# A change to a kernel

A Trainium2 kernel in Tile for eight cores. Each change is traced through the code before it is run; then its result is given, and at the end why.

## The inputs

From the reference program:

~~~python
kernel_name = 'mk_flamingo_gated_d1_seqx_r4_a30753'
~~~

The reference program's inputs, by name, type and shape, before any split over the cores:

~~~text
x: bfloat16 [32, 256, 256]
ctx_1024: bfloat16 [32, 256, 256]
g_xattn: bfloat16 [1]
g_ffn: bfloat16 [1]
L0_xattn_Wq: bfloat16 [256, 1024]
L0_xattn_Wkv: bfloat16 [256, 2048]
L0_xattn_Wout: bfloat16 [1024, 256]
L0_xattn_bout: bfloat16 [256]
L0_ffn_ln1_g: bfloat16 [256]
L0_ffn_ln1_b: bfloat16 [256]
L0_ffn_w1: bfloat16 [1024, 256]
L0_ffn_b1: bfloat16 [1024]
L0_ffn_ln2_g: bfloat16 [1024]
L0_ffn_ln2_b: bfloat16 [1024]
L0_ffn_w2: bfloat16 [256, 1024]
L0_ffn_b2: bfloat16 [256]
~~~

## The kernel

This version passes the check below. Lines that stand in the diff are not repeated here, as marked.

~~~python
import ml_dtypes
import numpy as np
from concourse import mybir
F32 = mybir.dt.float32
BF16 = mybir.dt.bfloat16
FP16 = mybir.dt.float16
AF = mybir.ActivationFunctionType
OP = mybir.AluOpType
AX = mybir.AxisListType
ET = mybir.EngineType
P = 128
D = 256
H = 1024
NT = 8
G = 2
NG = NT // G
MAGIC = 1536.0
LN_EPS = 1e-5
FLOOR = 1e-5
# ... lines 20 to 25 stand in the diff
    ident_bf = nc.inline_tensor(np.eye(P, dtype=ml_dtypes.bfloat16), name="ident_bf")
    ident_hf = nc.inline_tensor(np.eye(P, dtype=np.float16), name="ident_hf")
    x_v = ins["x"][:, :, :].rearrange("b s d -> (b s) d").rearrange("(p j) d -> p j d", p=P)
    c_v = ins["ctx_1024"][:, :, :].rearrange("b s d -> (b s) d").rearrange("(p j) d -> p j d", p=P)
    out_v = (
        out[:, :, :]
        .rearrange("b s d -> (b s) d")
        .rearrange("(r p j) d -> p r (j d)", r=8, p=P)
# ... lines 34 to 42 stand in the diff
        tc.psum_pool(name="psQ", bufs=1) as psQ,
        tc.psum_pool(name="psO", bufs=1) as psO,
    ):
        idb = const.tile([P, P], BF16, name="idb")
        idh = const.tile([P, P], FP16, name="idh")
        wv = const.tile([P, 2, H], BF16, name="wv")
        wo = const.tile([P, 8, D], BF16, name="wo")
        w1 = const.tile([P, 8 * D], BF16, name="w1")
        w2 = const.tile([P, 2 * H], BF16, name="w2")
        xs = [const.tile([P, G * D], BF16, name=f"xs{g}") for g in range(NG)]
# ... lines 53 to 59 stand in the diff
        g1b = const.tile([P, G * D], BF16, name="g1b")
        l1b = const.tile([P, G * D], BF16, name="l1b")
        g2b = const.tile([P, H], BF16, name="g2b")
        l2b = const.tile([P, H], BF16, name="l2b")
        gates = const.tile([P, 2], BF16, name="gates")
        def bcast(k):
# ... lines 66 to 301 stand in the diff
~~~

## The check

Each version is built for the chip and then run in the instruction-level simulator with its race detector on. The run must end, and the outputs must be finite and agree with the reference within bounds. A version can fail by a data race, a semaphore race, a deadlock, NaN or inf, wrong values, a read of memory that it has not written, or a refusal by the build. The simulator fills memory that was never written with NaN and refuses most reads of bytes that still belong to an earlier tile. Tile gives a tile its slot at its first write; tiles of one tag take their slots in the order in which the code first writes them, while other ready work may be reordered; a deadlock over slots is found when the kernel is built.

## Change 1, to the kernel above

~~~diff
--- before.py
+++ after.py
@@ -20,6 +20,68 @@
 def input_shard_spec():
     cores = ("core_a", "core_b", "hbm")
     return {"x": (cores, None, None), "ctx_1024": (cores, None, None)}
+R = dict(
+    gx=3.0, gf=6.0, bo=6.0, b2=10.0, wv0=3.9, wv1=4.6, wo=6.2, w1=8.4, idh=8.0, w2=13.5, b1=12.0, g1=11.0, g2=14.5, l2=15.5,
+    cs0=6.6, xs0=8.9, cs1=10.0, xs1=10.5, cs2=14.5, xs2=15.0, cs3=15.5, xs3=16.0,
+)
+class Graph:
+    def __init__(self):
+        self.ops = []
+        self.by = {}
+    def op(self, name, eng, cost, deps, fn, alloc=None, free=None, ready=0.0, due=None):
+        o = dict(name=name, eng=eng, cost=cost, deps=list(deps), fn=fn, alloc=alloc, free=free, ready=ready, due=due)
+        self.ops.append(o)
+        self.by[name] = o
+    def order(self, slots, lat=0.17):
+        succ = {o["name"]: [] for o in self.ops}
+        for o in self.ops:
+            for d in o["deps"]:
+                succ[d].append(o)
+        late = {}
+        def latest(o):
+            if o["name"] not in late:
+                ends = [latest(s) - lat for s in succ[o["name"]]]
+                if o["due"] is not None:
+                    ends.append(o["due"])
+                late[o["name"]] = min(ends, default=1e6) - o["cost"]
+            return late[o["name"]]
+        for o in self.ops:
+            latest(o)
+        clock = {}
+        done = {}
+        have = {k: [0.0] * n for k, n in slots.items()}
+        left = list(self.ops)
+        seq = []
+        while left:
+            best = None
+            for o in left:
+                if any(d not in done for d in o["deps"]):
+                    continue
+                if o["alloc"] and not have[o["alloc"]]:
+                    continue
+                t = max([o["ready"], clock.get(o["eng"], 0.0)] + [done[d] + lat for d in o["deps"]])
+                if o["alloc"]:
+                    t = max(t, min(have[o["alloc"]]) + lat)
+                key = (t, late[o["name"]])
+                if best is None or key < best[0]:
+                    best = (key, o, t)
+            start = best[2]
+            rival = [
+                o for o in left
+                if o["eng"] == best[1]["eng"]
+            ]
+            o = best[1]
+            if o["alloc"]:
+                have[o["alloc"]].remove(min(have[o["alloc"]]))
+            end = start + o["cost"]
+            clock[o["eng"]] = end
+            done[o["name"]] = end
+            if o["free"]:
+                have[o["free"]].append(end)
+            left.remove(o)
+            seq.append((start, o))
+        seq.sort(key=lambda p: p[0])
+        return seq
 def kernel(tc, ins, outs):
     nc = tc.nc
     out = outs[0]
@@ -34,9 +96,9 @@
     )
     with (
         tc.sbuf_pool(name="const", bufs=1) as const,
-        tc.sbuf_pool(name="work", bufs=3) as work,
+        tc.sbuf_pool(name="work", bufs=4) as work,
         tc.sbuf_pool(name="xst", bufs=4) as xst,
-        tc.sbuf_pool(name="small", bufs=6) as small,
+        tc.sbuf_pool(name="small", bufs=8) as small,
         tc.psum_pool(name="psU", bufs=2) as psU,
         tc.psum_pool(name="psY", bufs=1) as psY,
         tc.psum_pool(name="psX", bufs=1) as psX,
@@ -53,7 +115,7 @@
         cs = [const.tile([P, G * D], BF16, name=f"cs{g}") for g in range(NG)]
         b1row = const.tile([1, H], BF16, name="b1row")
         borow = const.tile([1, D], BF16, name="borow")
-        bog = const.tile([1, G * D], BF16, name="bog")
+        bog = const.tile([1, D], BF16, name="bog")
         ones1 = const.tile([1, P], BF16, name="ones1")
         onesf = const.tile([P, P], F32, name="onesf")
         b2b = const.tile([P, D], BF16, name="b2b")
@@ -66,236 +128,315 @@
             return ins[k][:].partition_broadcast(P)
         def half(v, g):
             return v[:, g * G : (g + 1) * G, :].rearrange("p j d -> p (j d)")
+        zero = const.tile([P, 512], BF16, name="zero")
+        nc.vector.memset(zero[:], 0.0)
         nc.scalar.preload_act_table(AF.Gelu)
-        nc.sync.dma_start(idb[:], ident_bf[:])
+        wv_v = ins["L0_xattn_Wkv"][:, H : 2 * H].rearrange("(k p) f -> p k f", p=P)
+        wo_v = ins["L0_xattn_Wout"][:, :].rearrange("(k p) f -> p k f", p=P)
+        nc.sync.dma_start(wv[:, :, 0:512], wv_v[:, :, 0:512])
+        nc.scalar.dma_start(idb[:], ident_bf[:])
+        nc.sync.dma_start(wv[:, :, 512:H], wv_v[:, :, 512:H])
         nc.scalar.dma_start(gates[:, 0:1], bcast("g_xattn"))
-        nc.sync.dma_start(wv[:], ins["L0_xattn_Wkv"][:, H : 2 * H].rearrange("(k p) f -> p k f", p=P))
-        nc.scalar.dma_start(wo[:], ins["L0_xattn_Wout"][:, :].rearrange("(k p) f -> p k f", p=P))
+        nc.sync.dma_start(wo[:, 0:4, :], wo_v[:, 0:4, :])
+        nc.scalar.dma_start(wo[:, 4:8, :], wo_v[:, 4:8, :])
         nc.sync.dma_start(cs[0][:], half(c_v, 0))
+        nc.scalar.dma_start(w1[:].rearrange("p (k f) -> p k f", k=8), ins["L0_ffn_w1"][:, :].rearrange("(k p) f -> p k f", p=P))
+        nc.gpsimd.dma_start(borow[:], ins["L0_xattn_bout"][:].partition_broadcast(1))
         nc.sync.dma_start(xs[0][:], half(x_v, 0))
-        nc.gpsimd.dma_start(borow[:], ins["L0_xattn_bout"][:].partition_broadcast(1))
         nc.gpsimd.dma_start(idh[:], ident_hf[:])
-        nc.sync.dma_start(w1[:].rearrange("p (k f) -> p k f", k=8), ins["L0_ffn_w1"][:, :].rearrange("(k p) f -> p k f", p=P))
         for i in range(G):
             nc.gpsimd.dma_start(g1b[:, i * D : (i + 1) * D], bcast("L0_ffn_ln1_g"))
             nc.gpsimd.dma_start(l1b[:, i * D : (i + 1) * D], bcast("L0_ffn_ln1_b"))
-        nc.gpsimd.dma_start(b1row[:], ins["L0_ffn_b1"][:].partition_broadcast(1))
         nc.sync.dma_start(cs[1][:], half(c_v, 1))
         nc.sync.dma_start(xs[1][:], half(x_v, 1))
         nc.gpsimd.dma_start(gates[:, 1:2], bcast("g_ffn"))
         nc.gpsimd.dma_start(b2b[:], bcast("L0_ffn_b2"))
+        nc.gpsimd.dma_start(b1row[:], ins["L0_ffn_b1"][:].partition_broadcast(1))
+        nc.sync.dma_start(w2[:].rearrange("p (k f) -> p k f", k=2), ins["L0_ffn_w2"][:, :].rearrange("(k p) f -> p k f", p=P))
         nc.gpsimd.dma_start(g2b[:], bcast("L0_ffn_ln2_g"))
         nc.gpsimd.dma_start(l2b[:], bcast("L0_ffn_ln2_b"))
-        nc.sync.dma_start(w2[:].rearrange("p (k f) -> p k f", k=2), ins["L0_ffn_w2"][:, :].rearrange("(k p) f -> p k f", p=P))
         for g in range(2, NG):
             nc.sync.dma_start(cs[g][:], half(c_v, g))
             nc.sync.dma_start(xs[g][:], half(x_v, g))
         nc.vector.memset(ones1[:], 1.0)
         nc.vector.memset(onesf[:], 1.0)
+        onesb = const.tile([P, P], BF16, name="onesb")
+        nc.vector.memset(onesb[:], 1.0)
         mhalf = const.tile([P, G], F32, name="mhalf")
         nc.vector.memset(mhalf[:], -0.5)
+        epst = const.tile([P, 1], F32, name="epst")
+        nc.vector.memset(epst[:], LN_EPS)
         tgx = const.tile([P, 1], F32, name="tgx")
-        nc.scalar.activation(tgx[:], gates[:, 0:1], AF.Tanh)
+        tgf = const.tile([P, 1], F32, name="tgf")
+        b2g = const.tile([P, G * D], F32, name="b2g")
         wvT = const.tile([P, 8, D], BF16, name="wvT")
+        M = const.tile([P, 2, D], BF16, name="M")
+        w1T = const.tile([P, 2, H], BF16, name="w1T")
+        w2T = const.tile([P, 8, D], BF16, name="w2T")
+        sc2 = const.tile([P, 1], F32, name="sc2")
+        gr = Graph()
+        op = gr.op
+        V, A, G_, T_ = nc.vector, nc.scalar, nc.gpsimd, nc.tensor
+        st8 = {}
+        def sm(name, w=1):
+            return const.tile([P, w], F32, name=name)
+        def warm():
+            pw = psU.tile([P, 512], F32, tag="U")
+            for _ in range(9):
+                nc.tensor.matmul(pw[:], zero[:, 0:P], zero[:], start=True, stop=True)
+        op("warm", "PE", 3.9, [], warm, alloc="U", free="U")
+        op("tgx", "ACT", 0.1, [], lambda: A.activation(tgx[:], gates[:, 0:1], AF.Tanh), ready=R["gx"])
+        op("tgf", "ACT", 0.1, [], lambda: A.activation(tgf[:], gates[:, 1:2], AF.Tanh), ready=R["gf"])
+        op("bog", "ACT", 0.25, ["tgx"], lambda: A.activation(bog[:], borow[:], AF.Copy, scale=tgx[0:1, :]), ready=R["bo"])
+        for i in range(G):
+            op(f"b2g{i}", "POOL", 0.45, ["tgf"], lambda i=i: G_.tensor_scalar(b2g[:, i * D : (i + 1) * D], b2b[:], tgf[:], 1.0, OP.mult, OP.mult), ready=R["b2"])
         for h in range(2):
-            pt = (psX if h == 0 else psQ).tile([P, 4, D], BF16, tag="T")
-            for i in range(4):
-                for c in range(2):
-                    n = h * 4 + i
-                    nc.tensor.transpose(pt[:, i, c * P : (c + 1) * P], wv[:, c, n * P : (n + 1) * P], idb[:])
-            nc.vector.tensor_copy(wvT[:, h * 4 : h * 4 + 4, :], pt[:])
-        M = const.tile([P, 2, D], BF16, name="M")
-        for c in range(2):
-            pm = psO.tile([P, D], F32, tag="O")
-            for n in range(8):
-                nc.tensor.matmul(pm[:], wvT[:, n, c * P : (c + 1) * P], wo[:, n, :], start=(n == 0), stop=(n == 7))
-            nc.scalar.activation(M[:, c, :], pm[:], AF.Copy, scale=tgx[:])
-        for i in range(G):
-            nc.scalar.activation(bog[:, i * D : (i + 1) * D], borow[:], AF.Copy, scale=tgx[0:1, :])
-        def absmean(w, name):
-            scr = work.tile([P, 2048], BF16, tag="wscr")
-            tot = const.tile([P, 1], F32, name=name + "tot")
-            nc.scalar.activation(scr[:], w[:], AF.Abs, accum_out=tot[:])
-            ps = psO.tile([P, 1], F32, tag="O")
-            nc.tensor.matmul(ps[:], onesf[:], tot[:], start=True, stop=True)
-            mean = const.tile([P, 1], F32, name=name + "mean")
-            nc.vector.tensor_scalar(mean[:], ps[:], 1.0 / (D * H), FLOOR, OP.mult, OP.max)
-            inv = const.tile([P, 1], F32, name=name + "inv")
-            nc.vector.reciprocal(inv[:], mean[:])
-            return mean, inv
-        def ternary(eng, w, inv, name):
-            q = const.tile([P, 2048], FP16, name=name + "q")
-            eng.tensor_scalar(q[:], w[:], inv[:], MAGIC, OP.mult, OP.add)
-            q2 = const.tile([P, 2048], FP16, name=name + "q2")
-            eng.tensor_scalar(q2[:], q[:], MAGIC + 1.0, MAGIC - 1.0, OP.min, OP.max)
-            return q2
-        xT = {}
-        xbs = {}
-        us = {}
-        def xstage(g):
-            pct = psX.tile([P, G, 2, P], BF16, tag="T")
-            for i in range(G):
-                for c in range(2):
-                    nc.tensor.transpose(pct[:, i, c, :], cs[g][:, i * D + c * P : i * D + (c + 1) * P], idb[:])
-            ctT = xst.tile([P, G, 2, P], BF16, tag="ctT")
-            nc.scalar.copy(ctT[:], pct[:])
-            py = psY.tile([P, G * D], F32, tag="Y")
-            for i in range(G):
-                sl = slice(i * D, (i + 1) * D)
-                nc.tensor.matmul(py[:, sl], idb[:], xs[g][:, sl], start=True, stop=False)
-                nc.tensor.matmul(py[:, sl], ones1[:], bog[:, sl], start=False, stop=False)
-                for c in range(2):
-                    nc.tensor.matmul(py[:, sl], ctT[:, i, c, :], M[:, c, :], start=False, stop=(c == 1))
-            st = small.tile([P, G, 6], F32, tag="st")
-            mv = small.tile([P, G, 2], F32, tag="mv")
-            for i in range(G):
-                nc.vector.bn_stats(st[:, i, :], py[:, i * D : (i + 1) * D])
-            for i in range(G):
-                nc.vector.bn_aggr(mv[:, i, :], st[:, i, :])
-            vv = small.tile([P, G], F32, tag="vv")
-            nc.vector.tensor_scalar(vv[:], mv[:, :, 1], 1.0 + LN_EPS, LN_EPS * LN_EPS, OP.mult, OP.add)
-            rr = small.tile([P, G], F32, tag="rr")
-            nc.gpsimd.tensor_tensor(rr[:], vv[:], mhalf[:], OP.pow)
-            xb = xst.tile([P, G * D], F32, tag="xb")
-            nc.vector.tensor_tensor(xb[:], py[:], b2g[:], OP.add)
-            nmr = small.tile([P, G], F32, tag="nmr")
-            nc.vector.scalar_tensor_tensor(nmr[:], mv[:, :, 0], -1.0, rr[:], OP.mult, OP.mult)
-            z = xst.tile([P, G * D], BF16, tag="z")
-            for i in range(G):
-                sl = slice(i * D, (i + 1) * D)
-                nc.scalar.activation(z[:, sl], py[:, sl], AF.Identity, bias=nmr[:, i : i + 1], scale=rr[:, i : i + 1])
-            z2 = xst.tile([P, G * D], BF16, tag="z2")
-            h1 = xst.tile([P, G, D], BF16, tag="h1")
-            nc.vector.tensor_tensor(z2[:], z[:], g1b[:], OP.mult)
-            nc.vector.tensor_tensor(h1[:].rearrange("p a b -> p (a b)"), z2[:], l1b[:], OP.add)
-            am = small.tile([P, G], F32, tag="am")
-            nc.vector.tensor_reduce(am[:], h1[:], AX.X, OP.max, apply_absolute_value=True)
-            amc = small.tile([P, G], F32, tag="amc")
-            nc.vector.tensor_scalar(amc[:], am[:], FLOOR, 1.0 / 127.0, OP.max, OP.mult)
-            s1 = small.tile([P, G], F32, tag="s1")
-            nc.vector.reciprocal(s1[:], amc[:])
-            stp = small.tile([P, G], F32, tag="stp")
-            nc.vector.tensor_scalar(stp[:], amc[:], mw1[:], None, OP.mult)
-            q1 = xst.tile([P, G, D], FP16, tag="q1")
-            hd = xst.tile([P, G, D], BF16, tag="hd")
-            for i in range(G):
-                nc.gpsimd.tensor_scalar(q1[:, i, :], h1[:, i, :], s1[:, i : i + 1], MAGIC, OP.mult, OP.add)
-                nc.gpsimd.tensor_scalar(hd[:, i, :], q1[:, i, :], -MAGIC, stp[:, i : i + 1], OP.add, OP.mult)
-            pht = psX.tile([P, G, 2, P], BF16, tag="T")
-            for i in range(G):
-                for c in range(2):
-                    nc.tensor.transpose(pht[:, i, c, :], hd[:, i, c * P : (c + 1) * P], idb[:])
-            hT = xst.tile([P, G, 2, P], BF16, tag="hT")
-            nc.scalar.copy(hT[:], pht[:])
-            xT[g] = hT
-            xbs[g] = xb
-        def main_a(j):
-            g, i = divmod(j, G)
-            hT = xT[g]
-            pu = psU.tile([P, H], F32, tag="U")
-            for f in range(2):
-                sl = slice(f * 512, (f + 1) * 512)
-                nc.tensor.matmul(pu[:, sl], ones1[:], b1row[:, sl], start=True, stop=False)
-                for c in range(2):
-                    nc.tensor.matmul(pu[:, sl], hT[:, i, c, :], w1T[:, c, sl], start=False, stop=(c == 1))
-            u = work.tile([P, H], BF16, tag="u")
-            su = small.tile([P, 2], F32, tag="su")
-            nc.scalar.activation(u[:], pu[:], AF.Gelu, accum_out=su[:, 0:1])
-            scr = work.tile([P, H], BF16, tag="scr")
-            nc.scalar.activation(scr[:], u[:], AF.Square, scale=1.0 / 32.0, accum_out=su[:, 1:2])
-            nm2 = small.tile([P, 1], F32, tag="nm2")
-            nc.vector.scalar_tensor_tensor(nm2[:], su[:, 0:1], -1.0 / (H * H), su[:, 0:1], OP.mult, OP.mult)
-            var = small.tile([P, 1], F32, tag="var")
-            nc.vector.tensor_scalar(var[:], nm2[:], su[:, 1:2], 0.0, OP.add, OP.max)
-            vae = small.tile([P, 1], F32, tag="vae")
-            nc.vector.tensor_scalar(vae[:], var[:], LN_EPS, None, OP.add)
-            r2 = small.tile([P, 1], F32, tag="r2")
-            nc.gpsimd.tensor_tensor(r2[:], vae[:], mhalf[:, 0:1], OP.pow)
-            me = small.tile([P, 1], F32, tag="me")
-            nc.vector.tensor_scalar(me[:], su[:, 0:1], 1.0 / H, None, OP.mult)
-            t = work.tile([P, H], BF16, tag="t")
-            nc.vector.tensor_scalar(t[:], u[:], me[:], r2[:], OP.subtract, OP.mult)
-            a = work.tile([P, H], BF16, tag="a")
-            nc.gpsimd.tensor_tensor(a[:], t[:], g2b[:], OP.mult)
-            c2 = work.tile([P, H], BF16, tag="c2")
-            nc.vector.tensor_tensor(c2[:], a[:], l2b[:], OP.add)
-            am2 = small.tile([P, 1], F32, tag="am2")
-            nc.vector.tensor_reduce(am2[:], c2[:], AX.X, OP.max, apply_absolute_value=True)
-            ac2 = small.tile([P, 1], F32, tag="ac2")
-            nc.vector.tensor_scalar(ac2[:], am2[:], FLOOR, 1.0 / 127.0, OP.max, OP.mult)
-            s2 = small.tile([P, 1], F32, tag="s2")
-            nc.vector.reciprocal(s2[:], ac2[:])
-            dq = small.tile([P, 1], F32, tag="dq")
-            nc.gpsimd.tensor_scalar(dq[:], ac2[:], sc2[:], 1.0, OP.mult, OP.mult)
-            q2 = work.tile([P, H], FP16, tag="q2")
-            nc.vector.tensor_scalar(q2[:], c2[:], s2[:], MAGIC, OP.mult, OP.add)
-            us[j] = (q2, dq)
-        def main_b(j):
-            g, i = divmod(j, G)
-            q2, dq = us.pop(j)
-            pq = psQ.tile([P, H], FP16, tag="T")
-            for n in range(8):
-                nc.tensor.transpose(pq[:, n * P : (n + 1) * P], q2[:, n * P : (n + 1) * P], idh[:])
-            qT = work.tile([P, H], BF16, tag="qT")
-            nc.scalar.activation(qT[:], pq[:], AF.Copy, bias=-MAGIC)
-            po = psO.tile([P, D], F32, tag="O")
-            for n in range(8):
-                nc.tensor.matmul(po[:], qT[:, n * P : (n + 1) * P], w2T[:, n, :], start=(n == 0), stop=(n == 7))
-            nc.vector.scalar_tensor_tensor(mine[j][:], po[:], dq[:], xbs[g][:, i * D : (i + 1) * D], OP.mult, OP.add)
-        mine = [const.tile([P, D], BF16, name=f"mine{j}") for j in range(NT)]
-        every = [const.tile([P, 8, D], BF16, name=f"every{j}") for j in range(NT)]
-        with tc.collective(
-            replica_groups=[list(range(8))], shared_outs=[e[:] for e in every], sems=NT
-        ) as cc:
-            mw1, inv1 = absmean(w1, "w1")
-            w1q = ternary(nc.vector, w1, inv1, "w1")
-            w1T = const.tile([P, 2, H], BF16, name="w1T")
-            for c in range(2):
-                pt = psQ.tile([P, H], FP16, tag="T")
-                for n in range(8):
-                    nc.tensor.transpose(pt[:, n * P : (n + 1) * P], w1q[:, n * D + c * P : n * D + (c + 1) * P], idh[:])
-                nc.vector.tensor_scalar(w1T[:, c, :], pt[:], -MAGIC, None, OP.add)
-            tgf = const.tile([P, 1], F32, name="tgf")
-            nc.scalar.activation(tgf[:], gates[:, 1:2], AF.Tanh)
-            b2g = const.tile([P, G * D], F32, name="b2g")
-            for i in range(G):
-                nc.gpsimd.tensor_scalar(b2g[:, i * D : (i + 1) * D], b2b[:], tgf[:], 1.0, OP.mult, OP.mult)
-            xstage(0)
-            xstage(1)
-            mw2, inv2 = absmean(w2, "w2")
-            w2q = ternary(nc.gpsimd, w2, inv2, "w2")
-            w2T = const.tile([P, 8, D], BF16, name="w2T")
-            for h in range(2):
-                pt = psQ.tile([P, 4, D], FP16, tag="T")
+            def wv_t(h=h):
+                pt = st8["wvp", h] = psU.tile([P, 4, D], BF16, tag="U", name="pt")
                 for i in range(4):
                     for c in range(2):
                         n = h * 4 + i
-                        nc.tensor.transpose(pt[:, i, c * P : (c + 1) * P], w2q[:, c * H + n * P : c * H + (n + 1) * P], idh[:])
-                nc.scalar.activation(w2T[:, h * 4 : h * 4 + 4, :], pt[:], AF.Copy, bias=-MAGIC)
-            sc2 = const.tile([P, 1], F32, name="sc2")
-            nc.vector.tensor_scalar(sc2[:], mw2[:], tgf[:], None, OP.mult)
-            main_a(0)
-            main_a(1)
-            xstage(2)
-            main_a(2)
-            main_b(0)
-            main_a(3)
-            main_b(1)
-            xstage(3)
-            main_a(4)
-            main_b(2)
-            main_a(5)
-            main_b(3)
-            main_a(6)
-            main_b(4)
-            main_a(7)
-            main_b(5)
-            main_b(6)
-            main_b(7)
+                        T_.transpose(pt[:, i, c * P : (c + 1) * P], wv[:, c, n * P : (n + 1) * P], idb[:])
+            def wv_e(h=h):
+                if h == 0:
+                    V.tensor_copy(wvT[:, 0:4, :], st8["wvp", h][:])
+                else:
+                    A.copy(wvT[:, 4:8, :], st8["wvp", h][:])
+            op(f"wvt{h}", "PE", 0.6, ["warm"], wv_t, alloc="U", ready=R[f"wv{h}"])
+            op(f"wve{h}", "DVE" if h == 0 else "ACT", 0.6 if h == 0 else 0.92, [f"wvt{h}"], wv_e, free="U")
+        for h in range(2):
+            for c in range(2):
+                def pm(h=h, c=c):
+                    if h == 0:
+                        st8["pm", c] = (psO if c == 0 else psY).tile([P, D], F32, tag="O" if c == 0 else "Y", name="pm")
+                    for n in range(h * 4, h * 4 + 4):
+                        T_.matmul(st8["pm", c][:], wvT[:, n, c * P : (c + 1) * P], wo[:, n, :], start=(n == 0), stop=(n == 7))
+                op(f"pm{h}{c}", "PE", 0.5, [f"wve{h}"] + ([f"pm0{c}"] if h else []), pm, alloc=("O" if c == 0 else "Y") if h == 0 else None, ready=R["wo"])
+        for c in range(2):
+            def mev(c=c):
+                if c == 0:
+                    A.activation(M[:, c, :], st8["pm", c][:], AF.Copy, scale=tgx[:])
+                else:
+                    V.tensor_scalar(M[:, c, :], st8["pm", c][:], tgx[:], None, OP.mult)
+            op(f"M{c}", "ACT" if c == 0 else "DVE", 0.4, [f"pm1{c}", "tgx"], mev, free="O" if c == 0 else "Y")
+        def weight(w, src, rdy, dstT):
+            tot = sm(w + "tot", 2)
+            mean = sm(w + "mean")
+            inv = sm(w + "inv")
+            q = const.tile([P, 2048], FP16, name=w + "q")
+            q2 = const.tile([P, 2048], FP16, name=w + "q2")
+            if w == "w1":
+                def aa():
+                    scr = work.tile([P, H], BF16, tag="scr", name="scr")
+                    A.activation(scr[:], src[:, 0:H], AF.Abs, accum_out=tot[:, 0:1])
+                op(w + "a0", "ACT", 1.04, [], aa, ready=rdy)
+                op(w + "a1", "DVE", 1.14, [], lambda: V.tensor_reduce(tot[:, 1:2], src[:, H:], AX.X, OP.add, apply_absolute_value=True), ready=rdy)
+                def msum():
+                    ps = st8[w + "ps"] = psO.tile([P, 1], F32, tag="O", name="ps")
+                    T_.matmul(ps[:], onesf[:], tot[:, 0:1], start=True, stop=False)
+                    T_.matmul(ps[:], onesf[:], tot[:, 1:2], start=False, stop=True)
+                op(w + "s", "PE", 0.7, [w + "a0", w + "a1"], msum, alloc="O")
+                op(w + "mean", "DVE", 0.07, [w + "s"], lambda: V.tensor_scalar(mean[:], st8[w + "ps"][:], 1.0 / (D * H), FLOOR, OP.mult, OP.max), free="O")
+            else:
+                ab = const.tile([P, 2048], BF16, name=w + "ab")
+                def a0():
+                    V.tensor_scalar(ab[:].bitcast(mybir.dt.uint16), src[:].bitcast(mybir.dt.uint16), 0x7FFF, None, OP.bitwise_and)
+                def msum():
+                    ps = st8[w + "ps"] = psQ.tile([P, 512], F32, tag="T", name="ps")
+                    for k in range(4):
+                        T_.matmul(ps[:], onesb[:], ab[:, k * 512 : (k + 1) * 512], start=(k == 0), stop=(k == 3))
+                op(w + "a", "DVE", 0.62, [], a0, ready=rdy)
+                op(w + "s", "PE", 0.9, [w + "a"], msum, alloc="Q")
+                op(w + "r", "DVE", 0.65, [w + "s"], lambda: V.tensor_reduce(tot[:, 0:1], st8[w + "ps"][:], AX.X, OP.add), free="Q")
+                op(w + "mean", "DVE", 0.07, [w + "r"], lambda: V.tensor_scalar(mean[:], tot[:, 0:1], 1.0 / (D * H), FLOOR, OP.mult, OP.max))
+            op(w + "inv", "DVE", 0.07, [w + "mean"], lambda: V.reciprocal(inv[:], mean[:]))
+            for f in range(2):
+                sl = slice(f * H, (f + 1) * H)
+                on_pool = w == "w2"
+                op(f"{w}q{f}", "POOL" if on_pool else "DVE", 0.95 if on_pool else 0.4, [w + "inv"],
+                   lambda sl=sl, e=(G_ if on_pool else V): e.tensor_scalar(q[:, sl], src[:, sl], inv[:], MAGIC, OP.mult, OP.add))
+                op(f"{w}c{f}", "DVE", 0.34, [f"{w}q{f}"], lambda sl=sl: V.tensor_scalar(q2[:, sl], q[:, sl], MAGIC + 1.0, MAGIC - 1.0, OP.min, OP.max))
+            return mean, q2
+        mw1, w1q = weight("w1", w1, R["w1"], w1T)
+        for f in range(2):
+            def w1t(f=f):
+                if f == 0:
+                    st8["w1p"] = psU.tile([P, 2, H], FP16, tag="U", name="w1p")
+                for n in range(f * 4, f * 4 + 4):
+                    for c in range(2):
+                        T_.transpose(st8["w1p"][:, c, n * P : (n + 1) * P], w1q[:, n * D + c * P : n * D + (c + 1) * P], idh[:])
+            op(f"w1t{f}", "PE", 0.6, [f"w1c{f}"] + (["w1t0"] if f else []), w1t, alloc="U" if f == 0 else None, ready=R["idh"])
+        op("w1e0", "DVE", 0.6, ["w1t1"], lambda: V.tensor_scalar(w1T[:, 0, :], st8["w1p"][:, 0, :], -MAGIC, None, OP.add))
+        op("w1e1", "ACT", 0.92, ["w1t1", "w1e0"], lambda: A.activation(w1T[:, 1, :], st8["w1p"][:, 1, :], AF.Copy, bias=-MAGIC), free="U")
+        gr.by["w1e1"]["deps"].remove("w1e0")
+        mw2, w2q = weight("w2", w2, R["w2"], w2T)
+        op("sc2", "DVE", 0.13, ["w2mean", "tgf"], lambda: V.tensor_scalar(sc2[:], mw2[:], tgf[:], None, OP.mult))
+        for h in range(2):
+            def w2t(h=h):
+                pt = st8["w2p", h] = psQ.tile([P, 4, D], FP16, tag="T", name="w2p")
+                for i in range(4):
+                    for c in range(2):
+                        n = h * 4 + i
+                        T_.transpose(pt[:, i, c * P : (c + 1) * P], w2q[:, c * H + n * P : c * H + (n + 1) * P], idh[:])
+            def w2e(h=h):
+                V.tensor_scalar(w2T[:, 4 * h : 4 * h + 4, :], st8["w2p", h][:], -MAGIC, None, OP.add)
+            op(f"w2t{h}", "PE", 0.6, ["w2c0", "w2c1"], w2t, alloc="Q")
+            op(f"w2e{h}", "DVE", 0.6, [f"w2t{h}"], w2e, free="Q")
+        for g in range(NG):
+            def tiles(g=g):
+                d = {}
+                for nm, dt in (("ctT", BF16), ("z", BF16), ("z2", BF16), ("h1", BF16), ("q1", FP16), ("hd", BF16), ("hT", BF16)):
+                    d[nm] = const.tile([P, G * D], dt, name=f"{nm}{g}")
+                d["xb"] = const.tile([P, G * D], F32, name=f"xb{g}")
+                d["st"] = const.tile([P, G, 6], F32, name=f"st{g}")
+                d["mv"] = const.tile([P, G, 2], F32, name=f"mv{g}")
+                for nm in ("vv", "rr", "nmr", "am", "amc", "s1", "stp"):
+                    d[nm] = sm(f"{nm}{g}", G)
+                return d
+            d = st8["x", g] = tiles()
+            def ctp(g=g, d=d):
+                p = d["pct"] = psX.tile([P, G * D], BF16, tag="T", name="pct")
+                for k in range(2 * G):
+                    T_.transpose(p[:, k * P : (k + 1) * P], cs[g][:, k * P : (k + 1) * P], idb[:])
+            def py(g=g, d=d):
+                p = d["py"] = psY.tile([P, G * D], F32, tag="Y", name="py")
+                for i in range(G):
+                    sl = slice(i * D, (i + 1) * D)
+                    T_.matmul(p[:, sl], idb[:], xs[g][:, sl], start=True, stop=False)
+                    T_.matmul(p[:, sl], ones1[:], bog[:], start=False, stop=False)
+                    for c in range(2):
+                        T_.matmul(p[:, sl], d["ctT"][:, i * D + c * P : i * D + (c + 1) * P], M[:, c, :], start=False, stop=(c == 1))
+            def bn(i, d=d):
+                V.bn_stats(d["st"][:, i, :], d["py"][:, i * D : (i + 1) * D])
+            def ag(i, d=d):
+                V.bn_aggr(d["mv"][:, i, :], d["st"][:, i, :])
+            op(f"ctp{g}", "PE", 0.3, [], ctp, alloc="X", ready=R[f"cs{g}"])
+            op(f"ctT{g}", "ACT", 0.5, [f"ctp{g}"], lambda d=d: A.copy(d["ctT"][:], d["pct"][:]), free="X")
+            op(f"py{g}", "PE", 1.1, [f"ctT{g}", "M0", "M1", "bog"], py, alloc="Y", ready=R[f"xs{g}"])
+            for i in range(G):
+                op(f"bn{g}{i}", "DVE", 0.33, [f"py{g}"], lambda i=i, f=bn: f(i))
+            for i in range(G):
+                op(f"ag{g}{i}", "DVE", 0.08, [f"bn{g}{i}"], lambda i=i, f=ag: f(i))
+            op(f"vv{g}", "DVE", 0.08, [f"ag{g}0", f"ag{g}1"], lambda d=d: V.tensor_scalar(d["vv"][:], d["mv"][:, :, 1], 1.0 + LN_EPS, LN_EPS * LN_EPS, OP.mult, OP.add))
+            op(f"rr{g}", "POOL", 0.66, [f"vv{g}"], lambda d=d: G_.tensor_tensor(d["rr"][:], d["vv"][:], mhalf[:], OP.pow))
+            op(f"nmr{g}", "DVE", 0.08, [f"rr{g}"], lambda d=d: V.scalar_tensor_tensor(d["nmr"][:], d["mv"][:, :, 0], -1.0, d["rr"][:], OP.mult, OP.mult))
+            for i in range(G):
+                op(f"z{g}{i}", "ACT", 0.45, [f"nmr{g}"], lambda i=i, d=d: A.activation(
+                    d["z"][:, i * D : (i + 1) * D], d["py"][:, i * D : (i + 1) * D], AF.Identity,
+                    bias=d["nmr"][:, i : i + 1], scale=d["rr"][:, i : i + 1]))
+            op(f"xb{g}", "DVE", 0.62, [f"py{g}", "b2g0", "b2g1"], lambda d=d: V.tensor_tensor(d["xb"][:], d["py"][:], b2g[:], OP.add))
+            op(f"yf{g}", "NONE", 0.0, [f"z{g}0", f"z{g}1", f"xb{g}"], lambda: None, free="Y")
+            op(f"z2{g}", "DVE", 0.34, [f"z{g}0", f"z{g}1"], lambda d=d: V.tensor_tensor(d["z2"][:], d["z"][:], g1b[:], OP.mult), ready=R["g1"])
+            op(f"h1{g}", "DVE", 0.34, [f"z2{g}"], lambda d=d: V.tensor_tensor(d["h1"][:], d["z2"][:], l1b[:], OP.add))
+            op(f"am{g}", "DVE", 0.6, [f"h1{g}"], lambda d=d: V.tensor_reduce(d["am"][:], d["h1"][:].rearrange("p (a b) -> p a b", a=G), AX.X, OP.max, apply_absolute_value=True))
+            op(f"amc{g}", "DVE", 0.07, [f"am{g}"], lambda d=d: V.tensor_scalar(d["amc"][:], d["am"][:], FLOOR, 1.0 / 127.0, OP.max, OP.mult))
+            op(f"s1{g}", "DVE", 0.08, [f"amc{g}"], lambda d=d: V.reciprocal(d["s1"][:], d["amc"][:]))
+            op(f"stp{g}", "DVE", 0.13, [f"amc{g}", "w1mean"], lambda d=d: V.tensor_scalar(d["stp"][:], d["amc"][:], mw1[:], None, OP.mult))
+            e, en, ec = (V, "DVE", 0.2) if g == 0 else (G_, "POOL", 0.48)
+            for i in range(G):
+                sl = slice(i * D, (i + 1) * D)
+                op(f"q1{g}{i}", en, ec, [f"s1{g}"], lambda i=i, sl=sl, d=d, e=e: e.tensor_scalar(d["q1"][:, sl], d["h1"][:, sl], d["s1"][:, i : i + 1], MAGIC, OP.mult, OP.add))
+                op(f"hd{g}{i}", en, ec, [f"q1{g}{i}", f"stp{g}"], lambda i=i, sl=sl, d=d, e=e: e.tensor_scalar(d["hd"][:, sl], d["q1"][:, sl], -MAGIC, d["stp"][:, i : i + 1], OP.add, OP.mult))
+            def htp(g=g, d=d):
+                p = d["pht"] = psX.tile([P, G * D], BF16, tag="T", name="pht")
+                for k in range(2 * G):
+                    T_.transpose(p[:, k * P : (k + 1) * P], d["hd"][:, k * P : (k + 1) * P], idb[:])
+            op(f"htp{g}", "PE", 0.3, [f"hd{g}0", f"hd{g}1"], htp, alloc="X")
+            op(f"hT{g}", "ACT", 0.5, [f"htp{g}"], lambda d=d: A.copy(d["hT"][:], d["pht"][:]), free="X")
+        mine = [const.tile([P, D], BF16, name=f"mine{j}") for j in range(NT)]
+        every = [const.tile([P, 8, D], BF16, name=f"every{j}") for j in range(NT)]
+        T_ACT = {0, 2, 4}
+        A_DVE = {6, 7}
+        Q_DVE = {7}
+        STEP = 4.8
+        FIRST = 34.0
+        incs = {}
+        env = {}
+        for j in range(NT):
+            g, i = divmod(j, G)
+            d = st8["x", g]
+            e = st8["t", j] = {}
+            for nm, w in (("su", 2), ("me", 1), ("nm", 1), ("vae", 1), ("r2", 1), ("nmr2", 1), ("am2", 1), ("ac2", 1), ("s2", 1), ("dq", 1)):
+                e[nm] = sm(f"{nm}_{j}", w)
+            def mm1(d=d, e=e, i=i):
+                p = e["pu"] = psU.tile([P, H], F32, tag="U", name="pu")
+                for f in range(2):
+                    sl = slice(f * 512, (f + 1) * 512)
+                    T_.matmul(p[:, sl], ones1[:], b1row[:, sl], start=True, stop=False)
+                    for c in range(2):
+                        T_.matmul(p[:, sl], d["hT"][:, i * D + c * P : i * D + (c + 1) * P], w1T[:, c, sl], start=False, stop=(c == 1))
+            def gelu(e=e):
+                e["u"] = work.tile([P, H], BF16, tag="u", name="u")
+                A.activation(e["u"][:], e["pu"][:], AF.Gelu, accum_out=e["su"][:, 0:1])
+            def square(e=e):
+                scr = work.tile([P, H], BF16, tag="scr", name="scr")
+                A.activation(scr[:], e["u"][:], AF.Square, scale=1.0 / 32.0, accum_out=e["su"][:, 1:2])
+            def tt(e=e, j=j):
+                e["t"] = work.tile([P, H], BF16, tag="t", name="t")
+                if j in T_ACT:
+                    A.activation(e["t"][:], e["u"][:], AF.Identity, bias=e["nmr2"][:], scale=e["r2"][:])
+                else:
+                    V.tensor_scalar(e["t"][:], e["u"][:], e["me"][:], e["r2"][:], OP.subtract, OP.mult)
+            def aa(e=e, j=j):
+                e["a"] = work.tile([P, H], BF16, tag="a", name="a")
+                (V if j in A_DVE else G_).tensor_tensor(e["a"][:], e["t"][:], g2b[:], OP.mult)
+            def cc2(e=e):
+                e["c2"] = work.tile([P, H], BF16, tag="c2", name="c2")
+                V.tensor_tensor(e["c2"][:], e["a"][:], l2b[:], OP.add)
+            def qq2(e=e):
+                e["q2"] = work.tile([P, H], FP16, tag="q2", name="q2")
+                V.tensor_scalar(e["q2"][:], e["c2"][:], e["s2"][:], MAGIC, OP.mult, OP.add)
+            def trq(e=e):
+                p = e["pq"] = psQ.tile([P, H], FP16, tag="T", name="pq")
+                for n in range(8):
+                    T_.transpose(p[:, n * P : (n + 1) * P], e["q2"][:, n * P : (n + 1) * P], idh[:])
+            def qT(e=e, j=j):
+                e["qT"] = work.tile([P, H], BF16, tag="qT", name="qT")
+                if j in Q_DVE:
+                    V.tensor_scalar(e["qT"][:], e["pq"][:], -MAGIC, None, OP.add)
+                else:
+                    A.activation(e["qT"][:], e["pq"][:], AF.Copy, bias=-MAGIC)
+            def mm2(e=e):
+                p = e["po"] = psO.tile([P, D], F32, tag="O", name="po")
+                for n in range(8):
+                    T_.matmul(p[:], e["qT"][:, n * P : (n + 1) * P], w2T[:, n, :], start=(n == 0), stop=(n == 7))
+            def fin(e=e, d=d, i=i, j=j):
+                V.scalar_tensor_tensor(mine[j][:], e["po"][:], e["dq"][:], d["xb"][:, i * D : (i + 1) * D], OP.mult, OP.add)
+            def send(j=j):
+                cc = env["cc"]
+                incs[j] = cc.remote_dma_broadcast_einops(every[j][:], mine[j][:], remote_sem=cc.sems[j], repeat="R p f -> S p R f")
+            op(f"mm1{j}", "PE", 1.5, [f"hT{g}", "w1e0", "w1e1"], mm1, alloc="U", ready=R["b1"])
+            op(f"gelu{j}", "ACT", 1.0, [f"mm1{j}"], gelu, free="U")
+            op(f"sq{j}", "ACT", 1.04, [f"gelu{j}"], square)
+            op(f"me{j}", "DVE", 0.07, [f"gelu{j}"], lambda e=e: V.tensor_scalar(e["me"][:], e["su"][:, 0:1], 1.0 / H, None, OP.mult))
+            op(f"nm{j}", "DVE", 0.13, [f"me{j}"], lambda e=e: V.scalar_tensor_tensor(e["nm"][:], e["me"][:], e["me"][:], epst[:], OP.mult, OP.subtract))
+            op(f"vae{j}", "DVE", 0.13, [f"nm{j}", f"sq{j}"], lambda e=e: V.tensor_scalar(e["vae"][:], e["su"][:, 1:2], e["nm"][:], LN_EPS, OP.subtract, OP.max))
+            op(f"r2{j}", "POOL", 0.52, [f"vae{j}"], lambda e=e: G_.tensor_tensor(e["r2"][:], e["vae"][:], mhalf[:, 0:1], OP.pow))
+            td = [f"r2{j}"]
+            if j in T_ACT:
+                op(f"nmr2{j}", "DVE", 0.13, td, lambda e=e: V.scalar_tensor_tensor(e["nmr2"][:], e["me"][:], -1.0, e["r2"][:], OP.mult, OP.mult))
+                td = [f"nmr2{j}"]
+            op(f"t{j}", "ACT" if j in T_ACT else "DVE", 0.95 if j in T_ACT else 0.46, td, tt)
+            op(f"a{j}", "DVE" if j in A_DVE else "POOL", 0.62 if j in A_DVE else 2.08, [f"t{j}"], aa, ready=R["g2"])
+            op(f"c{j}", "DVE", 0.62, [f"a{j}"], cc2, ready=R["l2"])
+            op(f"amx{j}", "DVE", 1.15, [f"c{j}"], lambda e=e: V.tensor_reduce(e["am2"][:], e["c2"][:], AX.X, OP.max, apply_absolute_value=True))
+            op(f"ac2{j}", "DVE", 0.07, [f"amx{j}"], lambda e=e: V.tensor_scalar(e["ac2"][:], e["am2"][:], FLOOR, 1.0 / 127.0, OP.max, OP.mult))
+            op(f"s2{j}", "DVE", 0.08, [f"ac2{j}"], lambda e=e: V.reciprocal(e["s2"][:], e["ac2"][:]))
+            op(f"dq{j}", "POOL", 0.23, [f"ac2{j}", "sc2"], lambda e=e: G_.tensor_scalar(e["dq"][:], e["ac2"][:], sc2[:], 1.0, OP.mult, OP.mult))
+            op(f"q2{j}", "DVE", 0.42, [f"s2{j}"], qq2)
+            op(f"trq{j}", "PE", 0.55, [f"q2{j}"], trq, alloc="Q", ready=R["idh"])
+            op(f"qT{j}", "DVE" if j in Q_DVE else "ACT", 0.6 if j in Q_DVE else 0.92, [f"trq{j}"], qT, free="Q")
+            op(f"mm2{j}", "PE", 1.0, [f"qT{j}", "w2e0", "w2e1"], mm2, alloc="O")
+            op(f"fin{j}", "DVE", 0.42, [f"mm2{j}", f"dq{j}", f"xb{g}"], fin, free="O", due=FIRST + STEP * j)
+            op(f"send{j}", "POOL", 0.1, [f"fin{j}"], send, due=FIRST + STEP * j + 6.0)
+        seq = gr.order({"U": 2, "Y": 1, "X": 1, "Q": 1, "O": 1})
+        with (
+            tc.collective(replica_groups=[list(range(8))], shared_outs=[e[:] for e in every], sems=NT) as cc,
+            tc.manual_schedule(engines={ET.PE, ET.Activation, ET.DVE, ET.Pool}),
+        ):
+            env["cc"] = cc
+            for _, o in seq:
+                o["fn"]()
             for j in range(NT):
-                inc = cc.remote_dma_broadcast_einops(
-                    every[j][:], mine[j][:], remote_sem=cc.sems[j], repeat="R p f -> S p R f"
-                )
-            for j in range(NT):
-                cc.wait_inc(cc.sems[j], inc, acquire=[every[j][:]])
+                cc.wait_inc(cc.sems[j], incs[j], acquire=[every[j][:]])
                 nc.sync.dma_start(out_v[:, :, j * D : (j + 1) * D], every[j][:])
~~~

### Trace

1. Hunks in diff order.
 - Adds table `R` and class `Graph` (host-side list scheduler).
 - `work` goes from 3 to 4 buffers and `small` from 6 to 8. `bog` shrinks to [1, D].
 - DMAs are reordered, and `wv` and `wo` are split in two. New constants are `zero`, `onesb`, `epst`, `b2g`, `w1T`, `w2T` and `sc2`.
 - All compute becomes `op(...)` closures with named deps and PSUM tokens U2, Y1, X1, Q1, O1.
 - Most x-stage temporaries and small per-tile scalars become `const` tiles.
 - Closures are emitted in `seq` order under `tc.manual_schedule`. Sends are interleaved, and the waits use `incs[j]`.

2. SBUF space, bytes per partition.
 - idb, idh 512; wv, wo, w1, w2, four xs, four cs 6×4096 = 24576. Sum 25088.
 - b1row 2048, borow 512, bog 512, ones1 256, onesf 512, b2b 512, g1b and l1b 2048, g2b and l2b 4096: 10496. Sum 35584.
 - zero 1024, onesb 256, wvT 4096, M 1024, w1T 4096, w2T 4096, b2g 2048: 16640. Sum 52224.
 - q and q2 for both weights 16384, w2ab 4096. Sum 72704.
 - Per g: seven of 1024 plus xb 2048 = 9216, times four = 36864. Sum 109568.
 - mine 4096, every 8×4096 = 32768. Sum 146432.
 - work: scr, u, t, a, c2, q2, qT, 7×2048×4 = 57344. Sum 203776.
 - Small tiles padded to 32 B: per g 64+32+7×32 = 320, times four 1280; per j 320, times eight 2560; weights 192; mhalf, epst, tgx, tgf, sc2, gates 192. That is 4224.
 - Total 208000. The Trainium skill's SBUF page leaves about 208 KiB = 212992 after the descriptor scratch. It fits by about 4,800 bytes; `xst` and `small` now hold no tile.

3. PSUM. U holds [P,H] F32 or `w1p` [P,2,H] FP16, 4 KiB each, so two slots take 4 banks. Y, X, Q and O take one bank each: `py` [P,512] F32, `pct` 1 KiB, `pq` and `w2p` 2 KiB, `po` 1 KiB. The total is 8.

4. Accumulation groups. Could the interleaved `pm` groups clear each other? c=0 sits in O and c=1 in Y, separate banks, with `start=(n == 0)` only in the h=0 half. In `py`, the i=1 `start=True` comes after i=0 finished its group. The skill's PSUM page says the flag clears bits, not data, so i=0's sums stay.

5. Does emission put any read before its write? A dependent starts at `done[d] + lat`, later than its producer's start, so the sort by start keeps every named edge. The remaining question is whether an edge is missing.
 - `bog`←tgx, `b2g`←tgf, `pm1c`←wve1 and pm0c, `M`←pm1c and tgx, `py`←ctT, M0, M1, bog.
 - `nmr`←rr←vv←ag, `z`←nmr, `hd`←q1 and stp, `stp`←w1mean, `mm1`←hT, w1e0, w1e1.
 - `w1t{f}` reads columns n*256 for n in f*4 to f*4+3, exactly half f, which `w1c{f}` writes.
 - `w2t`←both w2c; `dq`←sc2←w2mean, tgf; `fin`←mm2, dq, xb; `send`←fin.
 - `su[:, 0:1]` is written by gelu, read by `me`; `su[:, 1:2]` by sq, read by `vae`.
 None is missing. Loop variables are bound by defaults (`i=i`, `d=d`, `e=e`).

6. PSUM slots against issue order. A tile is requested after its token's freeing op has ended in the model.
 - U: `w1e1` alone frees w1p, though `w1e0` also reads it. Could a U tile be written before `w1e0` is issued? The remaining U users are `mm1`, which name w1e0; both wvt ops start near 4 to 5, long before w1t0. This ordering holds.
 - Y: `yf` collects z0, z1 and xb before releasing; pm01's tile is released by M1, which py0 needs.
 - Circular holding: O held by pm00 waits for wve1, which needs U; w1t0 could take U only after w1s, which needs O. X and Q holders release through one ACT or DVE op. No circle appears.

7. SBUF `work` slots are not tokens. Could `gelu4` be issued before `t0`, the last reader of u's first slot? Rough model:
 - warm ends 3.9, wvt0 4.07, wvt1 4.67, pm from 6.2, py0 near 9 to 10.1.
 - w1 mean near 11, rr0 near 12.1, z0 13 to 14, hT0 near 17.9.
 - mm1_0 about 18 to 19.6, gelu0 20 to 21, sq0 to 22, r2_0 to about 23, t0 near 23.5.
 - hT1 comes near 22.5, since py1 waits for yf0; hT2 comes near 27, behind yf1. Hence gelu4 is near 29, after t0.
 - Middle: t1 near 28 against gelu5 near 30.
 - Last: gelu6 and gelu7 wait for hT3, well past 32, while t2 and t3 fall near 30 to 33.
 The `late` tie-break favours the smaller due, FIRST + 4.8j. These are hand estimates, not an exact run.

8. Other tags. `scr` is never read. t is freed by a, a by c, c2 by amx and q2, q2 by trq, qT by mm2; each is a short chain, and the earlier j wins ties. Four slots exceed the estimated lead of two to three.

9. Values.
 - `nm` = me² − eps, `vae` = max(Σ(u/32)² − nm, eps) = E[u²] − me² + eps, since 32² = H.
 - On ACT, `nmr2` = −me·r2 gives the same t as the DVE form.
 - w2's mean: 0x7FFF clears the bf16 sign; `onesb` sums partitions over four 512-column pieces, then reduces along X, covering all 2048 columns.
 - w1 sums its two halves in two matmuls. MAGIC ± 1 is exact in FP16.

10. Operand rules. `G_` ops touch SBUF only. `xb` has one PSUM input. PSUM writes come only from TensorE, with BF16 or FP16 for transposes of the same dtype. Every operand starts at partition 0. `bog[:]` [1,256] against `ones1` [1,128] gives [128,256].

11. Sends. Each has its own `cc.sems[j]`, and `mine[j]` has one writer, `fin`. All eight sends are issued before the first `wait_inc`, and `incs[j]` is set by the matching send.

12. Weighing. No certain fault was found. The riskiest new access is gelu's fifth write into tag `u`, closed by `mm1` depending on `hT{g}` behind the single Y slot (`yf`), together with `bufs=4`. The narrow space total follows. The forecast is that the version passes, with slot deadlock the likeliest alternative.

Verdict before the run: it passes the check (chance of passing: 80 in 100).

### Result

The version read memory that it had not written, or went out of bounds.

~~~text
concourse.bass_interp.WorkerFailure: Worker process crashed during simulation: 1 (exit code 1), 2 (exit code 1), 3 (exit code 1), 4 (exit code 1), 5 (exit code 1), 6 (exit code 1), 7 (exit code 1), 8 (exit code 1)
Worker 1 raised RuntimeError: Attempt to read data for sbuf tensor z21_222 (id: 73) accessed memory that's uninitialized
(The other workers' errors are in this exception's `raised`, and on stderr.)
~~~

## Trying a fix

Worker 1's message names tile `z21`, the g=1 `z2` tile, which only `h11` reads. `Graph` keys `done`, `late` and `succ` by op name, and two names occur twice: `f"z2{g}"` at g=0, 1 and `f"z{g}{i}"` at g=2 both give `z20` and `z21`. Through `z20`, group 2's chain inherits the urgency of `h10`. With `xs2` ready at 15.0, `py2` therefore likely takes the single Y token before `py1`. Then `z` of group 2, i=1 marks `z21` done while the g=1 multiply still waits for `z10` and `z11`, so `h11` is emitted before its writer. `z22` and `yf2` can be released early in the same way. Every op needs its own name; renaming the multiply touches its definition and its one intended reference, in `h1{g}`. No other printed name pattern collides.

~~~diff
--- before.py
+++ after.py
@@ -327,6 +327,6 @@
             op(f"xb{g}", "DVE", 0.62, [f"py{g}", "b2g0", "b2g1"], lambda d=d: V.tensor_tensor(d["xb"][:], d["py"][:], b2g[:], OP.add))
             op(f"yf{g}", "NONE", 0.0, [f"z{g}0", f"z{g}1", f"xb{g}"], lambda: None, free="Y")
-            op(f"z2{g}", "DVE", 0.34, [f"z{g}0", f"z{g}1"], lambda d=d: V.tensor_tensor(d["z2"][:], d["z"][:], g1b[:], OP.mult), ready=R["g1"])
-            op(f"h1{g}", "DVE", 0.34, [f"z2{g}"], lambda d=d: V.tensor_tensor(d["h1"][:], d["z2"][:], l1b[:], OP.add))
+            op(f"zg{g}", "DVE", 0.34, [f"z{g}0", f"z{g}1"], lambda d=d: V.tensor_tensor(d["z2"][:], d["z"][:], g1b[:], OP.mult), ready=R["g1"])
+            op(f"h1{g}", "DVE", 0.34, [f"zg{g}"], lambda d=d: V.tensor_tensor(d["h1"][:], d["z2"][:], l1b[:], OP.add))
             op(f"am{g}", "DVE", 0.6, [f"h1{g}"], lambda d=d: V.tensor_reduce(d["am"][:], d["h1"][:].rearrange("p (a b) -> p a b", a=G), AX.X, OP.max, apply_absolute_value=True))
             op(f"amc{g}", "DVE", 0.07, [f"am{g}"], lambda d=d: V.tensor_scalar(d["amc"][:], d["am"][:], FLOOR, 1.0 / 127.0, OP.max, OP.mult))
~~~

With `zg0` to `zg3` distinct from `z00` to `z31`, `h1{g}` waits for its own multiply, and `zg2` and `yf2` wait for both activations of group 2. Tiles and space are unchanged. The emission order changes, since group 2 loses its false urgency. What remains is a hidden deadlock over the four `work` slots, which are not tokens, or a fault that the first crash hid; the due times make the former unlikely. Chance of passing: 85 in 100.

The patched version passed the check.

The pass confirms that separate names for the multiplies of the `z2` tiles cure the fault. They drop false edges, give `h11` back its wait for its own multiply, add no order beyond the edges that the code meant, and give up nothing of the change. The route by which `py2` overtakes `py1` was reasoned, not printed by the run, and the patched version was not run on a chip. Renaming the ACT ops instead, with their readers in `yf` and the multiply, would also serve; `op` would still accept a duplicate name.

## Why change 1 failed

A dependency in `Graph` is a string, and it guarantees the intended order only if exactly one op bears it. The rule is in the code: `done[o["name"]] = end` by either op of a shared name satisfies every dependent of both. Before the change no names were involved: `xstage` wrote `z2` and then read it for `h1` in program order.

A chip would be harmed: `h1` would add `l1b` to bytes not yet holding `z2` (not run).

The trace in hindsight. Step 5 went wrong. It claimed that the sort "keeps every named edge" and closed with "None is missing", assuming that each name means one op. Its list goes from `nmr`←rr←vv←ag, `z`←nmr to `hd`; it never visits `z2` or `h1`. Expanding both f-strings over `g` and `i` would have shown the clash, and `self.by[name] = o` overwrites silently.

Step 6 is false for group 2 as well: "`yf` collects z0, z1 and xb before releasing" does not hold where other ops can satisfy the first two deps.

Step 7 takes the groups in order through the Y slot, and step 12 leaned on `yf`; the token itself does not keep group 1 ahead of group 2. Step 7's "The `late` tie-break favours the smaller due" fails too, because group 2's front ops borrow group 0's `late`. Step 1 is wrong on a small point: `b2g`, `w1T` and `w2T` are not new constants, nor is `sc2`, since the removed lines already allocate them from `const`. The space total of step 2 recounts to 208000 bytes.

The trace named no second fault, and the patched version showed none; slot deadlock was only an alternative.

To carry over. Where a change orders instructions through a table keyed by built strings, expand each f-string over its full index ranges and check that no two ops get the same name, before trusting any dependency edge.
